# A change to a kernel

A Trainium2 kernel in raw Bass. Each change is traced through the code before it is run; then its result is given, and at the end why.

## The inputs

The reference program's inputs, by name, type and shape:

~~~text
x: float32 [64, 32, 512]
cond_128: float32 [64, 128]
fside_S_0: float32 [32]
L0_cond_W0: float32 [128, 128]
L0_cond_b0: float32 [128]
L0_cond_W1: float32 [128, 128]
L0_cond_b1: float32 [128]
L0_cond_W2: float32 [128, 8]
L0_cond_b2: float32 [8]
L0_cond_weight: float32 [8, 32, 32, 1]
L0_cond_bias_k: float32 [8, 32]
L0_ffn_W_org: float32 [512, 512]
L0_ffn_lora_down: float32 [8, 512, 64]
L0_ffn_lora_up: float32 [8, 64, 512]
L0_ffn_lora_keys: float32 [8, 128]
L0_ffn_Wq: float32 [128, 512]
L1_cond_weight: float32 [32, 8, 9]
L1_cond_c_weight: float32 [32, 128]
L1_ffn_up: float32 [16, 32, 128]
L1_ffn_down: float32 [16, 128, 32]
L1_ffn_perm: int32 [512]
~~~

## The kernel

This version passes the check below.

~~~python
from contextlib import ExitStack
import numpy as np
import concourse.bass as bass
from concourse import mybir
ALU = mybir.AluOpType
ACT = mybir.ActivationFunctionType
AX = mybir.AxisListType
F32 = mybir.dt.float32
F32R = mybir.dt.float32r
I32 = mybir.dt.int32
P = 128
B, C, L = 64, 32, 512
E, R, KD = 8, 64, 128
NK = 8
H, DH, MH = 16, 32, 128
TAPS, CG = 9, 8
PH = 4
M = L // PH
BG = P // C
NG = 2
NCH = B // (BG * NG)
TN = P * NG
CB = BG * NG
BANK = 512
TPB = BANK // TN
NL = (E * R // P) // TPB
HPB = BANK // TN
NB = H // HPB
HT = H * DH // P
HPT = P // DH
GR = 8
KR = GR // HPB
EARLY = 3
SCORE_SCALE = 1.0 / (C * float(KD) ** 0.5)
assert NCH % 2 == 0 and NG == 2 and NL == 2
TAPB = 3
PACK_A = dict(condT=B, W0=P, W1=P, W2=NK, b0=1, b1=1, cwT=C, side=C, b2=NK, ident=P)
PACK_B = dict(keysT=E, Wq=L, W3=TAPB * P, dn=H * DH)
def offsets(pack):
    at, out = 0, {}
    for name, n in pack.items():
        out[name] = (at, at + n)
        at += n
    return out, at
def adaln_ffn(nc, x, pack_a, pack_b, wK, Wt, down, up, upf, idx, out):
    col_a, width_a = offsets(PACK_A)
    col_b, width_b = offsets(PACK_B)
    ctx = ExitStack()
    with ctx:
        def sb(name, shape, dt=F32):
            return ctx.enter_context(nc.sbuf_tensor(name, shape, dt))
        def sem(name):
            return ctx.enter_context(nc.semaphore(name))
        def bank(name):
            return ctx.enter_context(nc.psum_tensor(name, [P, BANK], F32))
        ps_a = [bank("ps_a0"), bank("ps_a1")]
        ps_b = [bank("ps_b0"), bank("ps_b1")]
        ps_up = [bank("ps_up0"), bank("ps_up1")]
        ps_dn = bank("ps_dn")
        ps_c = bank("ps_c")
        pa = sb("pa", [P, width_a])
        pb = sb("pb", [P, width_b])
        def A(name):
            return pa[:, col_a[name][0]:col_a[name][1]]
        def Bp(name):
            return pb[:, col_b[name][0]:col_b[name][1]]
        wK_sb = sb("wK_sb", [NK, C * C + C])
        warm = sb("warm", [P, 2])
        stage_w = sb("stage_w", [P, 4, PH * L])
        Wt_h, Wt_l = sb("Wt_h", [P, PH, L], F32R), sb("Wt_l", [P, PH, L], F32R)
        dw_h, dw_l = sb("dw_h", [P, PH, L], F32R), sb("dw_l", [P, PH, L], F32R)
        up_h, up_l = sb("up_h", [P, PH, L], F32R), sb("up_l", [P, PH, L], F32R)
        upf_s = sb("upf_s", [P, H, MH], F32R)
        mixer = sb("mixer", [P, B // BG, P])
        mix_bias = sb("mix_bias", [P, B * C])
        conv_bias = sb("conv_bias", [P, B * C])
        kern = sb("kern", [B, C * C])
        kern_b, ctx_b = sb("kern_b", [B, C]), sb("ctx_b", [B, C])
        route = sb("route", [P, PH, E])
        h1, h2 = sb("h1", [P, B]), sb("h2", [P, B])
        lg, att = sb("lg", [B, NK]), sb("att", [B, NK])
        attT = sb("attT", [NK, B])
        stat = sb("stat", [B, 4])
        index = sb("index", [P, H + HT], I32)
        ig = index[:, 0:H]
        isc = index[:, H:H + HT]
        xs = sb("xs", [P, NG, L])
        xr = sb("xr", [P, NG, L])
        yf = sb("yf", [P, 2, L])
        y_h, y_l = sb("y_h", [P, PH, TN], F32R), sb("y_l", [P, PH, TN], F32R)
        ysum = sb("ysum", [P, PH, CB])
        sc_st = sb("sc_st", [CB, 4])
        coef_e = sb("coef_e", [CB, E])
        coef = sb("coef", [CB, E])
        coef_b = sb("coef_b", [CB, E, R])
        coefT = sb("coefT", [P, PH, CB])
        hf = sb("hf", [P, 2, TPB, TN])
        h_h, h_l = sb("h_h", [P, PH, TN], F32R), sb("h_l", [P, PH, TN], F32R)
        x1 = sb("x1", [P, NG, L])
        x1p = sb("x1p", [P, CB, M + 2])
        zf = sb("zf", [P, 2, BANK])
        z_h, z_l = sb("z_h", [P, PH, TN], F32R), sb("z_l", [P, PH, TN], F32R)
        x1T = sb("x1T", [P, PH, TN])
        gat = sb("gat", [P, GR, TN], F32R)
        act = sb("act", [P, KR, BANK])
        oT = sb("oT", [P, 2, TN])
        ztab = [nc.dram_tensor(f"ztab{n}", (2 * L, TN), F32, kind="Internal").ap() for n in range(2)]
        kern_tab = nc.dram_tensor("kern_tab", (B, C * C), F32, kind="Internal").ap()
        kern_b_tab = nc.dram_tensor("kern_b_tab", (1, B * C), F32, kind="Internal").ap()
        ctx_b_tab = nc.dram_tensor("ctx_b_tab", (1, B * C), F32, kind="Internal").ap()
        s_pa, s_pb, s_wk, s_idx = sem("pack_a_in"), sem("pack_b_in"), sem("kernels_in"), sem("index_in")
        s_wd, s_ww, s_wu, s_wf = sem("down_in"), sem("worg_in"), sem("up_in"), sem("heads_up_in")
        s_one = sem("warm_set")
        s_mz = sem("mixer_zeroed")
        s_pz = sem("pads_zeroed")
        s_cp = sem("cond_product")
        s_cg = sem("cond_gelu")
        s_dv = sem("vector_setup")
        s_ce = sem("cond_exp")
        s_kp = sem("kernel_products")
        s_kc, s_cc_b = sem("kernels_copied"), sem("context_added")
        s_kt, s_bt, s_ct_b = sem("kernels_stored"), sem("mix_bias_stored"), sem("conv_bias_stored")
        s_mx = sem("mixers_in")
        s_mb = [sem("mix_bias_in_first"), sem("mix_bias_in")]
        s_cb = sem("conv_bias_in")
        s_rp, s_rt = sem("route_product"), sem("route_set")
        s_hw, s_lw = sem("weights_high"), sem("weights_low")
        s_x = [sem(f"x_in{g}") for g in range(NG)]
        s_xc = sem("x_kept")
        s_mix, s_yf, s_yh, s_yl, s_ys = sem("mixed"), sem("y_full"), sem("y_high"), sem("y_low"), sem("y_summed")
        s_yu = sem("y_multiplied")
        s_sc, s_sm, s_se, s_sr = sem("scores"), sem("scores_max"), sem("scores_exp"), sem("scores_recip")
        s_cf, s_ct, s_cc = sem("coef_ready"), sem("coef_turned"), sem("coefT_copied")
        s_lo, s_hf, s_hh, s_hl = sem("lora_down"), sem("h_full"), sem("h_high"), sem("h_low")
        s_bu, s_x1 = sem("base_and_up"), sem("x1_ready")
        s_xp = [sem(f"x1_phases{g}") for g in range(NG)]
        s_cv, s_zf, s_zh, s_zl = sem("convolved"), sem("z_full"), sem("z_high"), sem("z_low")
        s_xt, s_xe = sem("x1_turned"), sem("x1T_copied")
        s_xo = [sem(f"x1T_out{g}") for g in range(NG)]
        s_zt = [sem(f"z_table{g}") for g in range(NG)]
        s_g = [sem(f"gathered{s}") for s in range(GR)]
        s_up, s_ga, s_dn, s_oe = sem("heads_up"), sem("activated"), sem("heads_down"), sem("oT_copied")
        s_so = [sem(f"scattered{s}") for s in range(2)]
        s_ix = sem("index_stepped")
        def before(eng, s, value):
            if not isinstance(value, int) or value > 0:
                eng.wait_ge(s, value)
        def there(j):
            return not isinstance(j, int) or 0 <= j < NCH
        block = ctx.enter_context(nc.Block())
        @block.sync
        def _(sp):
            def load_x(i, g):
                before(sp, s_mix, NG * (i - 1) + g + 1)
                before(sp, s_xc, NG * (i - 1) + g + 1)
                sp.dma_start(xs[:, g, :], x[bass.ds((i * NG + g) * P, P), :]).then_inc(s_x[g], 16)
            def phases(i, g):
                sp.wait_ge(s_x1, NG * i + g + 1)
                before(sp, s_xt, NG * (i - 1) + g + 1)
                for b in range(BG):
                    sp.dma_start(x1p[:, BG * g + b, 1:1 + M],
                                 x1[C * b:C * b + C, g, :].rearrange("c (r m) -> c r m", r=PH)).then_inc(s_xp[g], 16)
            def store_z(j, g, odd):
                if g == 0:
                    for s in range(GR):
                        before(sp, s_g[s], 16 * (H // GR) * (j - 1))
                cols = slice(P * g, P * g + P)
                sp.wait_ge(s_zh, NG * j + g + 1)
                sp.dma_start(ztab[odd][0:L, cols].rearrange("(m r) t -> m r t", r=PH),
                             z_h[:, :, cols].bitcast(F32)).then_inc(s_zt[g], 16)
                sp.wait_ge(s_zl, NG * j + g + 1)
                sp.dma_start(ztab[odd][L:2 * L, cols].rearrange("(m r) t -> m r t", r=PH),
                             z_l[:, :, cols].bitcast(F32)).then_inc(s_zt[g], 16)
                sp.wait_ge(s_xe, NG * j + g + 1)
                sp.dma_start(out[:, bass.ds(j * TN + P * g, P)].rearrange("(m r) t -> m r t", r=PH),
                             x1T[:, :, cols]).then_inc(s_xo[g], 16)
            def chunk(i, odd, more=True):
                for g in range(NG):
                    if there(i - 1):
                        store_z(i - 1, g, 1 - odd)
                    if more:
                        load_x(i + 1, g)
                for g in range(NG):
                    phases(i, g)
            sp.dma_start(pa[:, :], pack_a).then_inc(s_pa, 16)
            sp.dma_start(wK_sb[:, :], wK).then_inc(s_wk, 16)
            sp.dma_start(index[:, :], idx).then_inc(s_idx, 16)
            for g in range(NG):
                load_x(0, g)
            sp.dma_start(stage_w[:, 0, :], down).then_inc(s_wd, 16)
            sp.dma_start(pb[:, :], pack_b).then_inc(s_pb, 16)
            sp.dma_start(stage_w[:, 1, :], Wt).then_inc(s_ww, 16)
            sp.wait_ge(s_kc, 3)
            sp.dma_start(kern_tab[:, :], kern[:, :]).then_inc(s_kt, 16)
            sp.dma_start(kern_b_tab.rearrange("a (b o) -> (a b) o", b=B), kern_b[:, :]).then_inc(s_bt, 16)
            sp.wait_ge(s_mz, 1)
            sp.wait_ge(s_kt, 16)
            for q in range(BG):
                sp.dma_start(mixer[C * q:C * q + C, :, C * q:C * q + C],
                             kern_tab.rearrange("(g q) (i o) -> q i g o", q=BG, i=C)[q]).then_inc(s_mx, 16)
            sp.wait_ge(s_bt, 16)
            for s, cols in zip(s_mb, (slice(0, TN), slice(TN, B * C))):
                sp.dma_start(mix_bias[:, cols], kern_b_tab[:, cols].broadcast_to([P, cols.stop - cols.start])
                             ).then_inc(s, 16)
            sp.dma_start(stage_w[:, 2, :], up).then_inc(s_wu, 16)
            for q in range(HPT):
                sp.dma_start(stage_w[DH * q:DH * q + DH, 3, :], upf).then_inc(s_wf, 16)
            sp.wait_ge(s_cc_b, 1)
            sp.dma_start(ctx_b_tab.rearrange("a (b o) -> (a b) o", b=B), ctx_b[:, :]).then_inc(s_ct_b, 16)
            sp.wait_ge(s_ct_b, 16)
            sp.dma_start(conv_bias[:, :], ctx_b_tab.broadcast_to([P, B * C])).then_inc(s_cb, 16)
            sp.wait_ge(s_pz, 1)
            for i in range(3):
                chunk(i, i % 2)
            with sp.Fori(3, NCH - 2, 2) as i:
                chunk(i, 1)
                chunk(i + 1, 0)
            chunk(NCH - 1, 1, more=False)
            for g in range(NG):
                store_z(NCH - 1, g, 1)
            for g in range(NG):
                sp.wait_ge(s_xo[g], 16 * NCH)
            for s in range(2):
                sp.wait_ge(s_so[s], 16 * (HT // 2) * NCH)
        @block.gpsimd
        def _(pool):
            limit = pool.alloc_register("limit")
            def value(v):
                if isinstance(v, int):
                    return v
                pool.reg_mov(limit, v)
                return limit
            def gather(j, h, odd):
                free = value(NB * j + (h - GR) // HPB + 1 if h >= GR else NB * (j - 1) + (h + H - GR) // HPB + 1)
                pool.wait_ge(s_ix, 3)
                before(pool, s_up, free)
                pool.indirect_dma_start(
                    out=gat[:, h % GR, :].bitcast(F32), out_offset=None, in_=ztab[odd],
                    in_offset=bass.IndirectOffsetOnAxis(ap=ig[:, h:h + 1], axis=0),
                ).then_inc(s_g[h % GR], 16)
            def scatter(j, t):
                ready = value(HT * j + t + 1)
                pool.wait_ge(s_ix, 3)
                pool.wait_ge(s_oe, ready)
                pool.indirect_dma_start(
                    out=out.rearrange("l (c t) -> (l c) t", t=TN),
                    out_offset=bass.IndirectOffsetOnAxis(ap=isc[:, t:t + 1], axis=0),
                    in_=oT[:, t % 2, :], in_offset=None, compute_op=ALU.add,
                ).then_inc(s_so[t % 2], 16)
            def chunk(j, odd):
                for g in range(NG):
                    pool.wait_ge(s_zt[g], 32 * (j + 1))
                for h in range(GR):
                    gather(j, h, odd)
                if not isinstance(j, int) or j > 0:
                    scatter(j - 1, HT - 1)
                for h in range(GR, GR + HPT):
                    gather(j, h, odd)
                if not isinstance(j, int) or j > 0:
                    done = value(16 * (HT // 2) * j)
                    pool.wait_ge(s_ix, 3)
                    for s in range(2):
                        pool.wait_ge(s_so[s], done)
                    pool.tensor_scalar(isc[:, :], isc[:, :], 1.0, None, ALU.add).then_inc(s_ix, 1)
                    pool.wait_ge(s_ix, j + 3)
                for g in range(NG):
                    pool.wait_ge(s_xo[g], 16 * (j + 1))
                scatter(j, 0)
                for h in range(GR + HPT, H):
                    gather(j, h, odd)
                for t in range(1, HT - 1):
                    scatter(j, t)
            pool.memset(mixer[:, :, :], 0.0).then_inc(s_mz, 1)
            pool.memset(x1p[:, :, :], 0.0).then_inc(s_pz, 1)
            pool.wait_ge(s_idx, 16)
            pool.wait_ge(s_mz, 1)
            pool.wait_ge(s_pz, 1)
            for n, q in enumerate((1, 3)):
                rows = slice(DH * q, DH * q + DH)
                pool.tensor_scalar(ig[rows, :], ig[rows, :], float(L), None, ALU.add).then_inc(s_ix, 1)
                pool.wait_ge(s_ix, n + 1)
            pool.tensor_scalar(isc[:, :], isc[:, :], float(NCH), None, ALU.mult).then_inc(s_ix, 1)
            pool.wait_ge(s_ix, 3)
            chunk(0, 0)
            with pool.Fori(1, NCH - 1, 2) as j:
                chunk(j, 1)
                chunk(j + 1, 0)
            chunk(NCH - 1, 1)
            scatter(NCH - 1, HT - 1)
        @block.scalar
        def _(sc):
            def high(dst, src, s, value):
                sc.wait_ge(s, value)
                sc.copy(dst, src).then_inc(s_hw, 1)
            def y_high(i, g):
                if g == 0:
                    before(sc, s_bu, NG * (i - 1) + 1)
                else:
                    before(sc, s_yu, i)
                sc.wait_ge(s_yf, NG * i + g + 1)
                sc.copy(y_h[:, :, P * g:P * g + P],
                        yf[:, g, :].rearrange("p (r t) -> p r t", r=PH)).then_inc(s_yh, 1)
            def scores_exp(i):
                sc.wait_ge(s_sm, 2 * (i + 1))
                sc.activation(coef_e[:, :], ps_c[0:CB, 0:E], ACT.Exp, bias=sc_st[:, 1:2],
                              scale=SCORE_SCALE, accum_out=sc_st[:, 2:3]).then_inc(s_se, 1)
            def z_high(j, g):
                before(sc, s_zt[g], 32 * j)
                sc.wait_ge(s_zf, NG * j + g + 1)
                sc.copy(z_h[:, :, P * g:P * g + P].rearrange("p r (b o) -> p r b o", b=BG),
                        zf[:, g, :].rearrange("p (b r o) -> p r b o", b=BG, r=PH)).then_inc(s_zh, 1)
                before(sc, s_xo[g], 16 * j)
                sc.wait_ge(s_xt, NG * j + g + 1)
                sc.copy(x1T[:, :, P * g:P * g + P].rearrange("p r (b o) -> p r b o", b=BG),
                        ps_b[g][:, :].rearrange("p (b o r) -> p r b o", b=BG, r=PH)).then_inc(s_xe, 1)
            def h_high(i, n):
                before(sc, s_bu, NG * i)
                sc.wait_ge(s_hf, NL * i + n + 1)
                sc.copy(h_h[:, TPB * n:TPB * n + TPB, :], hf[:, n, :, :]).then_inc(s_hh, 1)
            def gelu(j, k):
                sc.wait_ge(s_up, NB * j + k + 1)
                if k >= KR:
                    sc.wait_ge(s_dn, HT * j + (k - KR) * HPB // HPT + 1)
                sc.activation(act[:, k % KR, :], ps_up[k % 2][:, :], ACT.Gelu).then_inc(s_ga, 1)
            def out_tile(j, t):
                sc.wait_ge(s_dn, HT * j + t + 1)
                before(sc, s_so[t % 2], 16 * ((HT // 2) * j + t // 2))
                sc.copy(oT[:, t % 2, :], ps_dn[:, 0:TN]).then_inc(s_oe, 1)
            def keep_x(i, g):
                sc.wait_ge(s_x[g], 16 * (i + 1))
                before(sc, s_x1, NG * (i - 1) + g + 1)
                sc.copy(xr[:, g, :], xs[:, g, :]).then_inc(s_xc, 1)
            def late_heads(j, k):
                if there(j):
                    gelu(j, k)
                    if k % 2 == 0:
                        out_tile(j, k // 2 - 1)
            def next_y(i, j):
                for g in range(NG):
                    if there(i):
                        y_high(i, g)
                    if there(j):
                        gelu(j, g)
                if there(i):
                    scores_exp(i)
                if there(j):
                    for k in range(NG, EARLY):
                        gelu(j, k)
                    out_tile(j, 0)
            def chunk(i):
                z_high(i - 1, 0)
                late_heads(i - 2, 3)
                for g in range(NG):
                    keep_x(i, g)
                h_high(i, 0)
                late_heads(i - 2, 4)
                z_high(i - 1, 1)
                late_heads(i - 2, 5)
                h_high(i, 1)
                late_heads(i - 2, 6)
                late_heads(i - 2, 7)
                if there(i - 2):
                    out_tile(i - 2, HT - 1)
                next_y(i + 1, i - 1)
            sc.wait_ge(s_one, 1)
            sc.activation(warm[:, 1:2], warm[:, 0:1], ACT.Gelu)
            sc.wait_ge(s_pa, 16)
            sc.wait_ge(s_cp, 1)
            sc.activation(h1[:, :], ps_c[:, 0:B], ACT.Gelu, bias=A("b0")).then_inc(s_cg, 1)
            sc.wait_ge(s_cp, 2)
            sc.activation(h2[:, :], ps_dn[:, 0:B], ACT.Gelu, bias=A("b1")).then_inc(s_cg, 1)
            sc.wait_ge(s_dv, 3)
            sc.activation(att[:, :], lg[:, :], ACT.Exp, bias=stat[:, 0:1],
                          accum_out=stat[:, 1:2]).then_inc(s_ce, 1)
            high(dw_h[:, :, :].rearrange("p r n -> p (r n)"), stage_w[:, 0, :], s_wd, 16)
            high(Wt_h[:, :, :].rearrange("p r n -> p (r n)"), stage_w[:, 1, :], s_ww, 16)
            for g in range(NG):
                keep_x(0, g)
            for g in range(NG):
                y_high(0, g)
            scores_exp(0)
            high(up_h[:, :, :].rearrange("p r n -> p (r n)"), stage_w[:, 2, :], s_wu, 16)
            for n in range(NL):
                h_high(0, n)
            high(upf_s[:, :, :].rearrange("p h m -> p (h m)"), stage_w[:, 3, :], s_wf, 16 * HPT)
            next_y(1, -1)
            for i in range(1, 3):
                chunk(i)
            with sc.Fori(3, NCH - 1) as i:
                chunk(i)
            chunk(NCH - 1)
            z_high(NCH - 1, 0)
            late_heads(NCH - 2, 3)
            z_high(NCH - 1, 1)
            for k in range(4, NB):
                late_heads(NCH - 2, k)
            out_tile(NCH - 2, HT - 1)
            for k in range(NB):
                gelu(NCH - 1, k)
                if k and k % 2 == 0:
                    out_tile(NCH - 1, k // 2 - 1)
            out_tile(NCH - 1, HT - 1)
        @block.vector
        def _(ve):
            def low(dst, src, high_part, n):
                ve.wait_ge(s_hw, n)
                ve.tensor_tensor(dst, src, high_part.bitcast(F32), ALU.subtract).then_inc(s_lw, 1)
            def y_full(i, g):
                ve.wait_ge(s_mix, NG * i + g + 1)
                bias = mix_bias[:, bass.ds(i * TN + P * g, P)].unsqueeze(1).broadcast_to([P, PH, P])
                ve.tensor_tensor(yf[:, g, :].rearrange("p (r t) -> p r t", r=PH),
                                 ps_a[g][:, :].rearrange("p (r t) -> p r t", r=PH), bias,
                                 ALU.add).then_inc(s_yf, 1)
                ve.wait_ge(s_yf, NG * i + g + 1)
                ve.tensor_reduce(ysum[:, :, BG * g:BG * g + BG],
                                 yf[:, g, :].rearrange("p (r b o) -> p r b o", r=PH, b=BG),
                                 AX.X, ALU.add).then_inc(s_ys, 1)
            def y_low(i, g):
                ve.wait_ge(s_yh, NG * i + g + 1)
                cols = slice(P * g, P * g + P)
                ve.tensor_tensor(y_l[:, :, cols], yf[:, g, :].rearrange("p (r t) -> p r t", r=PH),
                                 y_h[:, :, cols].bitcast(F32), ALU.subtract).then_inc(s_yl, 1)
            def scores_softmax(i):
                ve.wait_ge(s_sc, i + 1)
                ve.reduce_max(sc_st[:, 0:1], ps_c[0:CB, 0:E], AX.X).then_inc(s_sm, 1)
                ve.wait_ge(s_sm, 2 * i + 1)
                ve.tensor_scalar(sc_st[:, 1:2], sc_st[:, 0:1], -SCORE_SCALE, None, ALU.mult).then_inc(s_sm, 1)
                ve.wait_ge(s_se, i + 1)
                ve.reciprocal(sc_st[:, 3:4], sc_st[:, 2:3]).then_inc(s_sr, 1)
                ve.wait_ge(s_sr, i + 1)
                ve.tensor_scalar(coef_b[:, :, :], coef_e[:, :].unsqueeze(2).broadcast_to([CB, E, R]),
                                 sc_st[:, 3:4], None, ALU.mult).then_inc(s_cf, 1)
            def coef_turned(i):
                ve.wait_ge(s_ct, i + 1)
                ve.tensor_copy(coefT[:, :, :],
                               ps_c[:, P:P + PH * CB].rearrange("p (t b) -> p t b", t=PH)).then_inc(s_cc, 1)
            def z_full(j, g, bank=ps_a[0]):
                ve.wait_ge(s_cv, NG * j + g + 1)
                bias = conv_bias[:, bass.ds(j * TN + P * g, P)].rearrange("p (b o) -> p b o", b=BG)
                ve.tensor_tensor(zf[:, g, :].rearrange("p (b r o) -> p b r o", b=BG, r=PH),
                                 bank[:, :].rearrange("p (b r o) -> p b r o", b=BG, r=PH),
                                 bias.unsqueeze(2).broadcast_to([P, BG, PH, C]), ALU.add).then_inc(s_zf, 1)
            def z_low(j, g):
                before(ve, s_zt[g], 32 * j)
                ve.wait_ge(s_zh, NG * j + g + 1)
                ve.tensor_tensor(z_l[:, :, P * g:P * g + P].rearrange("p r (b o) -> p r b o", b=BG),
                                 zf[:, g, :].rearrange("p (b r o) -> p r b o", b=BG, r=PH),
                                 z_h[:, :, P * g:P * g + P].bitcast(F32).rearrange("p r (b o) -> p r b o", b=BG),
                                 ALU.subtract).then_inc(s_zl, 1)
            def h_full(i, n, bank=ps_a[1]):
                ve.wait_ge(s_lo, NL * i + n + 1)
                ve.wait_ge(s_cc, i + 1)
                by = coefT[:, TPB * n:TPB * n + TPB, :].unsqueeze(3).broadcast_to([P, TPB, CB, C])
                ve.tensor_tensor(hf[:, n, :, :].rearrange("p t (b o) -> p t b o", b=CB),
                                 bank[:, :].rearrange("p (t b o) -> p t b o", t=TPB, b=CB), by,
                                 ALU.mult).then_inc(s_hf, 1)
            def h_low(i, n):
                ve.wait_ge(s_hh, NL * i + n + 1)
                ve.tensor_tensor(h_l[:, TPB * n:TPB * n + TPB, :], hf[:, n, :, :],
                                 h_h[:, TPB * n:TPB * n + TPB, :].bitcast(F32), ALU.subtract).then_inc(s_hl, 1)
            def x1_sum(i, g):
                ve.wait_ge(s_bu, NG * i + g + 1)
                before(ve, s_xp[g], 16 * BG * i)
                ve.wait_ge(s_xc, NG * i + g + 1)
                ve.tensor_tensor(x1[:, g, :], ps_b[g][:, :], xr[:, g, :], ALU.add).then_inc(s_x1, 1)
            def chunk(i, more=True):
                z_full(i - 1, 0)
                z_low(i - 1, 0)
                coef_turned(i)
                h_full(i, 0)
                h_low(i, 0)
                z_full(i - 1, 1)
                z_low(i - 1, 1)
                h_full(i, 1)
                h_low(i, 1)
                sums(i, more)
            def sums(i, more=True):
                x1_sum(i, 0)
                if more:
                    for g in range(NG):
                        y_full(i + 1, g)
                    for g in range(NG):
                        y_low(i + 1, g)
                    scores_softmax(i + 1)
                x1_sum(i, 1)
            ve.memset(warm[:, :], 0.0).then_inc(s_one, 1)
            ve.wait_ge(s_cp, 3)
            ve.tensor_tensor(lg[:, :], ps_c[0:B, P:P + NK], A("b2")[0:B, :], ALU.add).then_inc(s_dv, 1)
            ve.wait_ge(s_dv, 1)
            ve.reduce_max(stat[:, 2:3], lg[:, :], AX.X).then_inc(s_dv, 1)
            ve.wait_ge(s_dv, 2)
            ve.tensor_scalar(stat[:, 0:1], stat[:, 2:3], -1.0, None, ALU.mult).then_inc(s_dv, 1)
            ve.wait_ge(s_ce, 1)
            ve.reciprocal(stat[:, 3:4], stat[:, 1:2]).then_inc(s_dv, 1)
            ve.wait_ge(s_dv, 4)
            ve.tensor_scalar(lg[:, :], att[:, :], stat[:, 3:4], None, ALU.mult).then_inc(s_dv, 1)
            ve.wait_ge(s_cp, 4)
            ve.tensor_copy(attT[:, :], ps_dn[0:NK, P:P + B]).then_inc(s_dv, 1)
            ve.wait_ge(s_kp, 1)
            ve.tensor_tensor(ctx_b[:, :], ps_up[1][0:B, 0:C], A("side")[0:B, :], ALU.add).then_inc(s_cc_b, 1)
            ve.wait_ge(s_kp, 2)
            ve.tensor_copy(kern_b[:, :], ps_up[0][0:B, 0:C]).then_inc(s_kc, 1)
            for n in range(C * C // BANK):
                ve.wait_ge(s_kp, n + 3)
                ve.tensor_copy(kern[:, BANK * n:BANK * n + BANK], ps_b[n][0:B, :]).then_inc(s_kc, 1)
            low(dw_l[:, :, :].rearrange("p r n -> p (r n)"), stage_w[:, 0, :],
                dw_h[:, :, :].rearrange("p r n -> p (r n)"), 1)
            ve.wait_ge(s_rp, 1)
            ve.tensor_copy(route[:, :, :], ps_up[0][:, P:P + PH * E].rearrange("p (r e) -> p r e", r=PH)).then_inc(s_rt, 1)
            low(Wt_l[:, :, :].rearrange("p r n -> p (r n)"), stage_w[:, 1, :],
                Wt_h[:, :, :].rearrange("p r n -> p (r n)"), 2)
            ve.wait_ge(s_mb[0], 16)
            for g in range(NG):
                y_full(0, g)
                y_low(0, g)
            scores_softmax(0)
            low(up_l[:, :, :].rearrange("p r n -> p (r n)"), stage_w[:, 2, :],
                up_h[:, :, :].rearrange("p r n -> p (r n)"), 3)
            coef_turned(0)
            for n in range(NL):
                h_full(0, n, ps_a[n])
                h_low(0, n)
            low(upf_s[2 * DH:P, :, :].rearrange("p h m -> p (h m)"), stage_w[2 * DH:P, 3, :],
                upf_s[2 * DH:P, :, :].rearrange("p h m -> p (h m)"), 4)
            ve.wait_ge(s_mb[1], 16)
            sums(0)
            ve.wait_ge(s_cb, 16)
            chunk(1)
            with ve.Fori(2, NCH - 1) as i:
                chunk(i)
            chunk(NCH - 1, more=False)
            for g in range(NG):
                z_full(NCH - 1, g, ps_a[g])
                z_low(NCH - 1, g)
        @block.tensor
        def _(pe):
            mm = pe.matmul
            def mix(i, g):
                pe.wait_ge(s_x[g], 16 * (i + 1))
                if g == 0:
                    before(pe, s_zf, NG * (i - 1))
                else:
                    before(pe, s_hf, NL * i)
                for r in range(PH):
                    last = mm(ps_a[g][:, P * r:P * r + P], xs[:, g, P * r:P * r + P],
                              mixer[:, i * NG + g, :], start=True, stop=True)
                last.then_inc(s_mix, 1)
            def scores(i):
                pe.wait_ge(s_ys, NG * (i + 1))
                before(pe, s_cc, i)
                for r in range(PH):
                    last = mm(ps_c[0:CB, 0:E], ysum[:, r, :], route[:, r, :], start=r == 0, stop=r == PH - 1)
                last.then_inc(s_sc, 1)
            def turn_coef(i):
                pe.wait_ge(s_cf, i + 1)
                for t in range(PH):
                    last = mm(ps_c[:, P + CB * t:P + CB * t + CB], coef_b[:, 2 * t:2 * t + 2, :],
                              A("ident")[0:CB, 0:CB], start=True, stop=True)
                last.then_inc(s_ct, 1)
            def conv(j, g, last_chunk=False):
                pe.wait_ge(s_xp[g], 16 * BG * (j + 1))
                bank = ps_a[g if last_chunk else 0]
                if g == 0 and not last_chunk:
                    pe.wait_ge(s_yf, NG * (j + 1) + 1)
                elif bank is ps_a[0]:
                    before(pe, s_zf, NG * j + g)
                else:
                    pe.wait_ge(s_hf, NL * (j + 1))
                for b in range(BG):
                    for k in range(TAPB):
                        last = mm(bank[:, P * b:P * b + P], x1p[:, BG * g + b, k:k + M],
                                  Bp("W3")[:, P * k:P * k + P], start=k == 0, stop=k == TAPB - 1)
                last.then_inc(s_cv, 1)
                pe.wait_ge(s_x1, NG * j + g + 1)
                for b in range(BG):
                    last = pe.transpose(ps_b[g][:, P * b:P * b + P], x1p[:, BG * g + b, 1:1 + M], A("ident"))
                last.then_inc(s_xt, 1)
            def split_product(dst, lh, ll, rh, rl, start, stop):
                mm(dst, lh, rh, start=start, stop=False)
                mm(dst, lh, rl, start=False, stop=False)
                return mm(dst, ll, rh, start=False, stop=stop)
            def lora_down(i, n, bank=ps_a[1]):
                if n == 0 or bank is ps_a[0]:
                    pe.wait_ge(s_yh, NG * (i + 1))
                    pe.wait_ge(s_yl, NG * (i + 1))
                    pe.wait_ge(s_yf, NG * (i + 1))
                elif there(i - 1):
                    pe.wait_ge(s_hf, NL * i + n)
                for t in range(TPB):
                    w = slice(P * (TPB * n + t), P * (TPB * n + t) + P)
                    for r in range(PH):
                        last = split_product(bank[:, TN * t:TN * t + TN], dw_h[:, r, w], dw_l[:, r, w],
                                             y_h[:, r, :], y_l[:, r, :], r == 0, r == PH - 1)
                last.then_inc(s_lo, 1)
            def up_head(j, h):
                k = h // HPB
                pe.wait_ge(s_g[h % GR], 16 * ((H // GR) * j + h // GR + 1))
                if h % HPB == 0 and k >= 2:
                    pe.wait_ge(s_ga, NB * j + k - 1)
                at = TN * (h % HPB)
                last = mm(ps_up[k % 2][:, at:at + TN], upf_s[:, h, :], gat[:, h % GR, :], start=True, stop=True)
                if h % HPB == HPB - 1:
                    last.then_inc(s_up, 1)
            def down_heads(j, t):
                pe.wait_ge(s_ga, NB * j + (t + 1) * HPT // HPB)
                before(pe, s_oe, HT * j + t)
                for q in range(HPT):
                    h = HPT * t + q
                    at = TN * (h % HPB)
                    last = mm(ps_dn[DH * q:DH * q + DH, 0:TN], Bp("dn")[:, DH * h:DH * h + DH],
                              act[:, (h // HPB) % KR, at:at + TN], start=True, stop=True)
                last.then_inc(s_dn, 1)
            def pair(j, k):
                if there(j):
                    for h in range(HPB * k, HPB * k + HPB):
                        up_head(j, h)
            def base_up(i, g, others=(), steps=range(2 * PH)):
                first = isinstance(i, int) and i == 0
                cols = slice(P * g, P * g + P)
                for s in steps:
                    r = s % PH
                    if s == 0 and first:
                        pe.wait_ge(s_yh, g + 1)
                        pe.wait_ge(s_yl, g + 1)
                        pe.wait_ge(s_lw, 2)
                    elif s == 0:
                        pe.wait_ge(s_xe, NG * (i - 1) + g + 1)
                    if s == PH and g == 0:
                        pe.wait_ge(s_hh, NL * (i + 1))
                        pe.wait_ge(s_hl, NL * (i + 1))
                        if first:
                            pe.wait_ge(s_lw, 3)
                    src = (y_h, y_l, Wt_h, Wt_l) if s < PH else (h_h, h_l, up_h, up_l)
                    last = split_product(ps_b[g][:, :], src[0][:, r, cols], src[1][:, r, cols],
                                         src[2][:, r, :], src[3][:, r, :], s == 0, s == 2 * PH - 1)
                    if s == 2 * PH - 1:
                        last.then_inc(s_bu, 1)
                    if s == PH - 1 and g == NG - 1:
                        last.then_inc(s_yu, 1)
                    for at, work, *which in others:
                        if at == s:
                            work(*which)
            def down(j, t):
                if there(j):
                    down_heads(j, t)
            def chunk(i, more=True):
                conv(i - 1, 0)
                pair(i - 2, 3)
                turn_coef(i)
                lora_down(i, 0)
                down(i - 2, 1)
                pair(i - 2, 4)
                conv(i - 1, 1)
                pair(i - 2, 5)
                lora_down(i, 1)
                down(i - 2, 2)
                pair(i - 2, 6)
                base_up(i, 0, [(1, pair, i - 2, 7), (4, down, i - 2, 3)])
                if more:
                    for g in range(NG):
                        mix(i + 1, g)
                after = [(1, pair, i - 1, 0), (3, pair, i - 1, 1), (6, down, i - 1, 0), (7, pair, i - 1, 2)]
                if more:
                    after.append((4, scores, i + 1))
                base_up(i, 1, after)
            pe.wait_ge(s_pa, 16)
            mm(ps_c[:, 0:B], A("W0"), A("condT"), start=True, stop=True).then_inc(s_cp, 1)
            pe.wait_ge(s_cg, 1)
            mm(ps_dn[:, 0:B], A("W1"), h1[:, :], start=True, stop=True).then_inc(s_cp, 1)
            pe.wait_ge(s_cg, 2)
            mm(ps_c[0:B, P:P + NK], h2[:, :], A("W2"), start=True, stop=True).then_inc(s_cp, 1)
            pe.wait_ge(s_dv, 5)
            pe.transpose(ps_dn[0:NK, P:P + B], lg[:, :], A("ident")[0:B, 0:B]).then_inc(s_cp, 1)
            mm(ps_up[1][0:B, 0:C], A("condT"), A("cwT"), start=True, stop=True).then_inc(s_kp, 1)
            pe.wait_ge(s_dv, 6)
            pe.wait_ge(s_wk, 16)
            mm(ps_up[0][0:B, 0:C], attT[:, :], wK_sb[:, C * C:C * C + C], start=True, stop=True).then_inc(s_kp, 1)
            for n in range(C * C // BANK):
                mm(ps_b[n][0:B, :], attT[:, :], wK_sb[:, BANK * n:BANK * n + BANK],
                   start=True, stop=True).then_inc(s_kp, 1)
            pe.wait_ge(s_pb, 16)
            pe.wait_ge(s_kc, 1)
            for r in range(PH):
                last = mm(ps_up[0][:, P + E * r:P + E * r + E], Bp("Wq")[:, P * r:P * r + P], Bp("keysT"),
                          start=True, stop=True)
            last.then_inc(s_rp, 1)
            pe.wait_ge(s_mx, 16 * BG)
            for g in range(NG):
                mix(0, g)
            base_up(0, 0, steps=range(PH))
            pe.wait_ge(s_rt, 1)
            scores(0)
            pe.wait_ge(s_lw, 1)
            lora_down(0, 0, ps_a[0])
            turn_coef(0)
            lora_down(0, 1, ps_a[1])
            base_up(0, 1, steps=range(PH))
            base_up(0, 0, steps=range(PH, 2 * PH))
            for g in range(NG):
                mix(1, g)
            base_up(0, 1, [(PH + 1, scores, 1)], range(PH, 2 * PH))
            pe.wait_ge(s_lw, 4)
            chunk(1)
            with pe.Fori(2, NCH - 1) as i:
                chunk(i)
            chunk(NCH - 1, more=False)
            conv(NCH - 1, 0, last_chunk=True)
            pair(NCH - 2, 3)
            conv(NCH - 1, 1, last_chunk=True)
            down(NCH - 2, 1)
            pair(NCH - 2, 4)
            pair(NCH - 2, 5)
            down(NCH - 2, 2)
            pair(NCH - 2, 6)
            pair(NCH - 2, 7)
            down(NCH - 2, 3)
            for k in range(NB):
                pair(NCH - 1, k)
                if k and k % 2 == 0:
                    down(NCH - 1, k // 2 - 1)
            down(NCH - 1, HT - 1)
def phased(a, axis):
    a = np.moveaxis(a, axis, -1)
    a = a.reshape(*a.shape[:-1], M, PH).swapaxes(-1, -2).reshape(*a.shape[:-1], L)
    return np.moveaxis(a, -1, axis)
def conv_blocks(w):
    out = np.zeros((C, PH, TAPB, PH, C), w.dtype)
    for o in range(C):
        rows = slice(o // CG * CG, o // CG * CG + CG)
        for rp in range(PH):
            for k in range(TAPB):
                for r in range(PH):
                    tap = PH * k + rp - r
                    if 0 <= tap < TAPS:
                        out[rows, rp, k, r, o] = w[o, :, tap]
    return out.reshape(P, TAPB * P)
def by_partition(a):
    return a.reshape(-1, P, a.shape[1]).swapaxes(0, 1).reshape(P, -1)
def kernel(**inputs):
    import concourse.bacc as bacc
    from concourse.bass_utils import run_bass_kernel_spmd
    a = {k: np.asarray(v) for k, v in inputs.items()}
    perm = a["L1_ffn_perm"]
    pack_a = [a["cond_128"].T, a["L0_cond_W0"], a["L0_cond_W1"], a["L0_cond_W2"], a["L0_cond_b0"][:, None],
              a["L0_cond_b1"][:, None], a["L1_cond_c_weight"].T, np.tile(a["fside_S_0"], (P, 1)),
              np.tile(a["L0_cond_b2"], (P, 1)), np.eye(P, dtype=np.float32)]
    pack_b = [a["L0_ffn_lora_keys"].T, phased(a["L0_ffn_Wq"], 1), conv_blocks(a["L1_cond_weight"]),
              a["L1_ffn_down"].transpose(1, 0, 2).reshape(MH, H * DH)]
    arrays = {
        "x": phased(a["x"].reshape(B * C, L), 1),
        "pack_a": np.concatenate(pack_a, 1),
        "pack_b": np.concatenate(pack_b, 1),
        "wK": np.concatenate([a["L0_cond_weight"][..., 0].swapaxes(1, 2).reshape(NK, C * C), a["L0_cond_bias_k"]], 1),
        "Wt": by_partition(phased(phased(a["L0_ffn_W_org"].T, 0), 1)),
        "down": by_partition(phased(a["L0_ffn_lora_down"].transpose(1, 0, 2).reshape(L, E * R), 0)),
        "up": by_partition(phased(a["L0_ffn_lora_up"].reshape(E * R, L), 1)),
        "upf": a["L1_ffn_up"].transpose(1, 0, 2).reshape(DH, H * MH),
        "idx": np.concatenate([np.tile(perm.reshape(H, DH).T, (HPT, 1)), perm.reshape(HT, P).T], 1),
    }
    nc = bacc.Bacc("TRN2", target_bir_lowering=False, num_devices=1)
    feed, args = {}, []
    for name, v in arrays.items():
        v = feed[f"in_{name}"] = np.ascontiguousarray(v)
        args.append(nc.dram_tensor(f"in_{name}", v.shape, mybir.dt.from_np(v.dtype), kind="ExternalInput").ap())
    args.append(nc.dram_tensor("out_t", (L, B * C), F32, kind="ExternalOutput").ap())
    adaln_ffn(nc, *args)
    r = run_bass_kernel_spmd(nc, [feed], core_ids=[0])
    return np.ascontiguousarray(r.results[0]["out_t"].T.reshape(B, C, L))
~~~

## The check

Each version is built for the chip and then run in the instruction-level simulator with its race detector on. The run must end, and the outputs must be finite and agree with the reference within bounds. A version can fail by a data race, a semaphore race, a deadlock, NaN or inf, wrong values, a read of memory that it has not written, or a refusal by the build. The simulator fills memory that was never written with NaN and refuses most reads of bytes that still belong to an earlier tile.

## Change 1, to the kernel above

~~~diff
--- before.py
+++ after.py
@@ -31,6 +31,7 @@
 GR = 8
 KR = GR // HPB
 EARLY = 3
+WARM = 3
 SCORE_SCALE = 1.0 / (C * float(KD) ** 0.5)
 assert NCH % 2 == 0 and NG == 2 and NL == 2
 TAPB = 3
@@ -71,19 +72,22 @@
         dw_h, dw_l = sb("dw_h", [P, PH, L], F32R), sb("dw_l", [P, PH, L], F32R)
         up_h, up_l = sb("up_h", [P, PH, L], F32R), sb("up_l", [P, PH, L], F32R)
         upf_s = sb("upf_s", [P, H, MH], F32R)
+        upf_x = sb("upf_x", [P, H // HPB, MH], F32R)
         mixer = sb("mixer", [P, B // BG, P])
         mix_bias = sb("mix_bias", [P, B * C])
         conv_bias = sb("conv_bias", [P, B * C])
-        kern = sb("kern", [B, C * C])
+        kern = sb("kern", [P, BANK])
         kern_b, ctx_b = sb("kern_b", [B, C]), sb("ctx_b", [B, C])
         route = sb("route", [P, PH, E])
         h1, h2 = sb("h1", [P, B]), sb("h2", [P, B])
         lg, att = sb("lg", [B, NK]), sb("att", [B, NK])
         attT = sb("attT", [NK, B])
         stat = sb("stat", [B, 4])
-        index = sb("index", [P, H + HT], I32)
+        index = sb("index", [P, H + H // HPB + HT], I32)
         ig = index[:, 0:H]
-        isc = index[:, H:H + HT]
+        ig_pair = index[:, H:H + H // HPB]
+        isc = index[:, H + H // HPB:]
+        isc_last = sb("isc_last", [P, HT], I32)
         xs = sb("xs", [P, NG, L])
         xr = sb("xr", [P, NG, L])
         yf = sb("yf", [P, 2, L])
@@ -125,6 +129,7 @@
         s_cb = sem("conv_bias_in")
         s_rp, s_rt = sem("route_product"), sem("route_set")
         s_hw, s_lw = sem("weights_high"), sem("weights_low")
+        s_hx, s_lx = sem("pairs_high"), sem("pairs_low")
         s_x = [sem(f"x_in{g}") for g in range(NG)]
         s_xc = sem("x_kept")
         s_mix, s_yf, s_yh, s_yl, s_ys = sem("mixed"), sem("y_full"), sem("y_high"), sem("y_low"), sem("y_summed")
@@ -145,6 +150,8 @@
         def before(eng, s, value):
             if not isinstance(value, int) or value > 0:
                 eng.wait_ge(s, value)
+        def pair_bank(k, q):
+            return (ps_up, ps_b)[q][k % 2]
         def there(j):
             return not isinstance(j, int) or 0 <= j < NCH
         block = ctx.enter_context(nc.Block())
@@ -190,8 +197,8 @@
             sp.dma_start(stage_w[:, 0, :], down).then_inc(s_wd, 16)
             sp.dma_start(pb[:, :], pack_b).then_inc(s_pb, 16)
             sp.dma_start(stage_w[:, 1, :], Wt).then_inc(s_ww, 16)
-            sp.wait_ge(s_kc, 3)
-            sp.dma_start(kern_tab[:, :], kern[:, :]).then_inc(s_kt, 16)
+            sp.wait_ge(s_kc, 2)
+            sp.dma_start(kern_tab.rearrange("b (h n) -> h b n", n=BANK), kern[:, :]).then_inc(s_kt, 16)
             sp.dma_start(kern_b_tab.rearrange("a (b o) -> (a b) o", b=B), kern_b[:, :]).then_inc(s_bt, 16)
             sp.wait_ge(s_mz, 1)
             sp.wait_ge(s_kt, 16)
@@ -225,29 +232,37 @@
         @block.gpsimd
         def _(pool):
             limit = pool.alloc_register("limit")
+            SET = 4
             def value(v):
                 if isinstance(v, int):
                     return v
                 pool.reg_mov(limit, v)
                 return limit
+            def gather_pair(k):
+                pool.wait_ge(s_ix, SET)
+                pool.wait_ge(s_up, NB * (NCH - 2) + (H - GR + k) // HPB + 1)
+                pool.indirect_dma_start(
+                    out=gat[:, k, :].bitcast(F32), out_offset=None, in_=ztab[1],
+                    in_offset=bass.IndirectOffsetOnAxis(ap=ig_pair[:, k:k + 1], axis=0),
+                ).then_inc(s_g[k], 16)
             def gather(j, h, odd):
                 free = value(NB * j + (h - GR) // HPB + 1 if h >= GR else NB * (j - 1) + (h + H - GR) // HPB + 1)
-                pool.wait_ge(s_ix, 3)
+                pool.wait_ge(s_ix, SET)
                 before(pool, s_up, free)
                 pool.indirect_dma_start(
                     out=gat[:, h % GR, :].bitcast(F32), out_offset=None, in_=ztab[odd],
                     in_offset=bass.IndirectOffsetOnAxis(ap=ig[:, h:h + 1], axis=0),
                 ).then_inc(s_g[h % GR], 16)
-            def scatter(j, t):
+            def scatter(j, t, index=isc):
                 ready = value(HT * j + t + 1)
-                pool.wait_ge(s_ix, 3)
+                pool.wait_ge(s_ix, SET)
                 pool.wait_ge(s_oe, ready)
                 pool.indirect_dma_start(
                     out=out.rearrange("l (c t) -> (l c) t", t=TN),
-                    out_offset=bass.IndirectOffsetOnAxis(ap=isc[:, t:t + 1], axis=0),
+                    out_offset=bass.IndirectOffsetOnAxis(ap=index[:, t:t + 1], axis=0),
                     in_=oT[:, t % 2, :], in_offset=None, compute_op=ALU.add,
                 ).then_inc(s_so[t % 2], 16)
-            def chunk(j, odd):
+            def chunk(j, odd, scatters=HT - 1):
                 for g in range(NG):
                     pool.wait_ge(s_zt[g], 32 * (j + 1))
                 for h in range(GR):
@@ -258,35 +273,48 @@
                     gather(j, h, odd)
                 if not isinstance(j, int) or j > 0:
                     done = value(16 * (HT // 2) * j)
-                    pool.wait_ge(s_ix, 3)
+                    pool.wait_ge(s_ix, SET)
                     for s in range(2):
                         pool.wait_ge(s_so[s], done)
-                    pool.tensor_scalar(isc[:, :], isc[:, :], 1.0, None, ALU.add).then_inc(s_ix, 1)
-                    pool.wait_ge(s_ix, j + 3)
+                    pool.tensor_scalar(isc, isc, 1.0, None, ALU.add).then_inc(s_ix, 1)
+                    pool.wait_ge(s_ix, j + SET)
                 for g in range(NG):
                     pool.wait_ge(s_xo[g], 16 * (j + 1))
                 scatter(j, 0)
                 for h in range(GR + HPT, H):
                     gather(j, h, odd)
-                for t in range(1, HT - 1):
+                for t in range(1, scatters):
                     scatter(j, t)
             pool.memset(mixer[:, :, :], 0.0).then_inc(s_mz, 1)
             pool.memset(x1p[:, :, :], 0.0).then_inc(s_pz, 1)
             pool.wait_ge(s_idx, 16)
             pool.wait_ge(s_mz, 1)
             pool.wait_ge(s_pz, 1)
+            pool.tensor_scalar(isc_last[:, :], isc, float(NCH), float(NCH - 1), ALU.mult, ALU.add).then_inc(s_ix, 1)
+            pool.wait_ge(s_ix, 1)
+            pool.tensor_scalar(isc, isc, float(NCH), None, ALU.mult).then_inc(s_ix, 1)
+            pool.wait_ge(s_ix, 2)
             for n, q in enumerate((1, 3)):
                 rows = slice(DH * q, DH * q + DH)
-                pool.tensor_scalar(ig[rows, :], ig[rows, :], float(L), None, ALU.add).then_inc(s_ix, 1)
-                pool.wait_ge(s_ix, n + 1)
-            pool.tensor_scalar(isc[:, :], isc[:, :], float(NCH), None, ALU.mult).then_inc(s_ix, 1)
-            pool.wait_ge(s_ix, 3)
+                low_rows = index[rows, 0:H + H // HPB]
+                pool.tensor_scalar(low_rows, low_rows, float(L), None, ALU.add).then_inc(s_ix, 1)
+                pool.wait_ge(s_ix, n + 3)
             chunk(0, 0)
-            with pool.Fori(1, NCH - 1, 2) as j:
+            with pool.Fori(1, NCH - 3, 2) as j:
                 chunk(j, 1)
                 chunk(j + 1, 0)
-            chunk(NCH - 1, 1)
-            scatter(NCH - 1, HT - 1)
+            chunk(NCH - 3, 1)
+            chunk(NCH - 2, 0, scatters=2)
+            for g in range(NG):
+                pool.wait_ge(s_zt[g], 32 * NCH)
+            for k in range(NB):
+                gather_pair(k)
+                if k % HT == HT - 1:
+                    scatter(NCH - 2, 2 + k // HT)
+            for g in range(NG):
+                pool.wait_ge(s_xo[g], 16 * NCH)
+            for t in range(HT):
+                scatter(NCH - 1, t, isc_last)
         @block.scalar
         def _(sc):
             def high(dst, src, s, value):
@@ -383,6 +411,8 @@
             for n in range(NL):
                 h_high(0, n)
             high(upf_s[:, :, :].rearrange("p h m -> p (h m)"), stage_w[:, 3, :], s_wf, 16 * HPT)
+            sc.copy(upf_x[2 * DH:P, :, :], stage_w[2 * DH:P, 3, :].rearrange("p (k h m) -> p k h m", h=HPB, m=MH)[:, :, 1, :]
+                    ).then_inc(s_hx, 1)
             next_y(1, -1)
             for i in range(1, 3):
                 chunk(i)
@@ -396,7 +426,10 @@
                 late_heads(NCH - 2, k)
             out_tile(NCH - 2, HT - 1)
             for k in range(NB):
-                gelu(NCH - 1, k)
+                for q in range(HPB):
+                    sc.wait_ge(s_up, NB * (NCH - 1) + HPB * k + q + 1)
+                    last = sc.activation(act[:, k, TN * q:TN * q + TN], pair_bank(k, q)[:, 0:TN], ACT.Gelu)
+                last.then_inc(s_ga, 1)
                 if k and k % 2 == 0:
                     out_tile(NCH - 1, k // 2 - 1)
             out_tile(NCH - 1, HT - 1)
@@ -500,9 +533,8 @@
             ve.tensor_tensor(ctx_b[:, :], ps_up[1][0:B, 0:C], A("side")[0:B, :], ALU.add).then_inc(s_cc_b, 1)
             ve.wait_ge(s_kp, 2)
             ve.tensor_copy(kern_b[:, :], ps_up[0][0:B, 0:C]).then_inc(s_kc, 1)
-            for n in range(C * C // BANK):
-                ve.wait_ge(s_kp, n + 3)
-                ve.tensor_copy(kern[:, BANK * n:BANK * n + BANK], ps_b[n][0:B, :]).then_inc(s_kc, 1)
+            ve.wait_ge(s_kp, 3)
+            ve.tensor_copy(kern[:, :], ps_b[0][:, :]).then_inc(s_kc, 1)
             low(dw_l[:, :, :].rearrange("p r n -> p (r n)"), stage_w[:, 0, :],
                 dw_h[:, :, :].rearrange("p r n -> p (r n)"), 1)
             ve.wait_ge(s_rp, 1)
@@ -522,6 +554,10 @@
                 h_low(0, n)
             low(upf_s[2 * DH:P, :, :].rearrange("p h m -> p (h m)"), stage_w[2 * DH:P, 3, :],
                 upf_s[2 * DH:P, :, :].rearrange("p h m -> p (h m)"), 4)
+            ve.tensor_tensor(upf_x[0:2 * DH, :, :],
+                             stage_w[0:2 * DH, 3, :].rearrange("p (k h m) -> p k h m", h=HPB, m=MH)[:, :, 0, :],
+                             upf_s[0:2 * DH, :, :].rearrange("p (k h) m -> p k h m", h=HPB)[:, :, 0, :].bitcast(F32),
+                             ALU.subtract).then_inc(s_lx, 1)
             ve.wait_ge(s_mb[1], 16)
             sums(0)
             ve.wait_ge(s_cb, 16)
@@ -601,6 +637,13 @@
                 last = mm(ps_up[k % 2][:, at:at + TN], upf_s[:, h, :], gat[:, h % GR, :], start=True, stop=True)
                 if h % HPB == HPB - 1:
                     last.then_inc(s_up, 1)
+            def up_pair(k):
+                pe.wait_ge(s_g[k], 16 * ((H // GR) * (NCH - 1) + 1))
+                pe.wait_ge(s_ga, NB * (NCH - 1) + k - 1)
+                for q in range(HPB):
+                    rows, bank = slice(2 * DH * q, 2 * DH * q + 2 * DH), pair_bank(k, q)
+                    mm(bank[:, 0:TN], upf_s[rows, HPB * k + q, :], gat[rows, k, :], start=True, stop=False)
+                    mm(bank[:, 0:TN], upf_x[rows, k, :], gat[rows, k, :], start=False, stop=True).then_inc(s_up, 1)
             def down_heads(j, t):
                 pe.wait_ge(s_ga, NB * j + (t + 1) * HPT // HPB)
                 before(pe, s_oe, HT * j + t)
@@ -676,14 +719,17 @@
             pe.wait_ge(s_wk, 16)
             mm(ps_up[0][0:B, 0:C], attT[:, :], wK_sb[:, C * C:C * C + C], start=True, stop=True).then_inc(s_kp, 1)
             for n in range(C * C // BANK):
-                mm(ps_b[n][0:B, :], attT[:, :], wK_sb[:, BANK * n:BANK * n + BANK],
-                   start=True, stop=True).then_inc(s_kp, 1)
+                last = mm(ps_b[0][B * n:B * n + B, :], attT[:, :], wK_sb[:, BANK * n:BANK * n + BANK],
+                          start=True, stop=True)
+            last.then_inc(s_kp, 1)
             pe.wait_ge(s_pb, 16)
             pe.wait_ge(s_kc, 1)
             for r in range(PH):
                 last = mm(ps_up[0][:, P + E * r:P + E * r + E], Bp("Wq")[:, P * r:P * r + P], Bp("keysT"),
                           start=True, stop=True)
             last.then_inc(s_rp, 1)
+            for _ in range(WARM):
+                mm(ps_dn[:, :], A("ident"), Bp("Wq"), start=True, stop=True)
             pe.wait_ge(s_mx, 16 * BG)
             for g in range(NG):
                 mix(0, g)
@@ -714,8 +760,11 @@
             pair(NCH - 2, 6)
             pair(NCH - 2, 7)
             down(NCH - 2, 3)
+            pe.wait_ge(s_hx, 1)
+            pe.wait_ge(s_lx, 1)
+            pe.wait_ge(s_xe, NG * NCH)
             for k in range(NB):
-                pair(NCH - 1, k)
+                up_pair(k)
                 if k and k % 2 == 0:
                     down(NCH - 1, k // 2 - 1)
             down(NCH - 1, HT - 1)
@@ -755,7 +804,9 @@
         "down": by_partition(phased(a["L0_ffn_lora_down"].transpose(1, 0, 2).reshape(L, E * R), 0)),
         "up": by_partition(phased(a["L0_ffn_lora_up"].reshape(E * R, L), 1)),
         "upf": a["L1_ffn_up"].transpose(1, 0, 2).reshape(DH, H * MH),
-        "idx": np.concatenate([np.tile(perm.reshape(H, DH).T, (HPT, 1)), perm.reshape(HT, P).T], 1),
+        "idx": np.concatenate([
+            np.tile(perm.reshape(H, DH).T, (HPT, 1)),
+            np.repeat(perm.reshape(H // HPB, HPB, 1, DH), 2, 2).reshape(H // HPB, P).T, perm.reshape(HT, P).T], 1),
     }
     nc = bacc.Bacc("TRN2", target_bir_lowering=False, num_devices=1)
     feed, args = {}, []
~~~

### Trace

1. The hunks in order.
 - Constants: `WARM = 3`.
 - Buffers: new `upf_x` [128, 8, 128]; `kern` becomes [128, 512]; `index` widens to 28 columns with `ig_pair`; new `isc_last`. `act` is not in this hunk.
 - Semaphores `s_hx`, `s_lx`; helper `pair_bank` over `ps_up` and `ps_b`.
 - SP: one store of `kern` through a rearranged `kern_tab`, waiting `s_kc` 2.
 - Pool: `SET = 4`, `gather_pair`, `scatter` with an index argument, `isc_last` setup, loop end moved, tail rewritten.
 - ScalarE: copy into `upf_x` upper rows; the last chunk's Gelu loop is rewritten onto `act[:, k, ...]`.
 - VectorE: one `kern` copy; subtraction into `upf_x` lower rows.
 - TensorE: `up_pair`; kernel products into halves of `ps_b[0]`; warm matmuls on `ps_dn`; tail waits.
 - Host: `idx` gains paired columns.

2. Constants by hand: TN = 256, HPB = 512/256 = 2, NB = 16/2 = 8, KR = 8/2 = 4, HT = 4, HPT = 4, NCH = 64/8 = 8.

3. Does SBUF still fit? Bytes per partition:
 - `pa` 2120, `pb` 5664, `wK_sb` 4224, `warm` 8: 12016.
 - `stage_w` 32768 and six weight splits 49152: 93936.
 - `upf_s` 8192, `upf_x` 4096, `mixer` 8192, two biases 16384: 130800.
 - `kern` 2048, `kern_b`/`ctx_b` 256, `route` 128, `h1`/`h2` 512, `lg`/`att` 64, `attT` 256, `stat` 16, `index` 112, `isc_last` 16: 134208.
 - `xs`, `xr`, `yf` 12288, `y_h`/`y_l` 8192, `ysum` through `coefT` 2384: 157072.
 - `hf` 4096, `h_h`/`h_l` 8192, `x1` 4096, `x1p` 4160, `zf` 4096, `z_h`/`z_l` 8192: 189904.
 - `x1T` 4096, `gat` 8192, `act` 8192, `oT` 2048: 212432.
 The Trainium skill's SBUF page gives about 208 KiB usable, 212992 bytes. The margin is a few hundred bytes, and rounding each tensor to 32 bytes costs 112. It fits, tightly.

4. Is `kern` whole before its store? TensorE writes partitions 0 to 63 and 64 to 127 of `ps_b[0]`, both `start=True`, in different quadrants, so the clears do not meet. `last.then_inc(s_kp, 1)` makes `s_kp` 3, and the copy waits 3. `s_kc` reaches 2 (`kern_b`, `kern`), which is what SP waits for. The target has dims [2, 64, 512] against source [128, 512]. Element order agrees: partition 64h + b goes to half h of row b. Whether the builder accepts the unequal ranks is not stated in the Trainium skill; this stays a small open risk.

5. Warm matmuls: `mm(ps_dn[:, :], A("ident"), Bp("Wq"))` reads packs waited for by `s_pa` and `s_pb`. The last reader of `ps_dn` is the `attT` copy, which raises `s_dv` to 6, and TensorE already waited on 6. `down_heads` later starts fresh with `start=True`. Closed.

6. Index setup. `isc_last` is raw*8 + 7 at `s_ix` 1, read before `isc` is scaled; `isc` is scaled at 2; rows 32..63 and 96..127 of 24 columns gain L at 3 and 4. `SET` is 4. In chunk j the step raises `s_ix` to j + 4 and waits for exactly that. `Fori(1, 5, 2)` covers chunks 1 to 4, then 5 and 6 follow. Chunk 7 uses `isc_last`, so it needs no seventh step. Closed.

7. Pair data. Host order is (head in pair, repeat, 32), so rows 0:32 and 32:64 hold head 2k from the high and low tables, rows 64:128 head 2k+1. For q = 0, `upf_s` rows 0:64 are high weights and `upf_x` holds stage minus high. For q = 1, `upf_s` rows 64:128 were overwritten with the low part and `upf_x` holds the copied high part. Both terms add up to the full product. TensorE waits `s_hx` 1 and `s_lx` 1, and the vector subtraction follows the `s_hw` 4 wait in `low`. Closed.

8. Gather slots. `gather_pair(0)` waits `s_up` 48 + 4 + 1 = 53: pair 4 of chunk 6, which read heads 8 and 9. k = 3 waits 54; k = 7 waits 56. Each slot's last reader is covered. `s_g[k]` reaches 16*15 with this gather, which `up_pair` waits for. Scatters (6,2) and (6,3) come after k = 3 and k = 7, so each semaphore still gets 16 increments of 16 over the run. Closed.

9. Banks in `up_pair`. k = 0 uses `ps_up[0]` and `ps_b[0]`; k = 2 reuses them and waits `s_ga` 56 + 1, the Gelu of pair 0. `s_xe` 16 covers the transpose copies out of both `ps_b` banks. `s_up` rises twice per pair: after pair k, half q, it is 56 + 2k + q + 1, which is ScalarE's wait. Closed.

10. The Gelu destination. The new loop is `for k in range(NB):` with `sc.activation(act[:, k, TN * q:TN * q + TN], pair_bank(k, q)[:, 0:TN], ACT.Gelu)`. Are there NB slots in `act`? The allocation, untouched, is `act = sb("act", [P, KR, BANK])`, four slots. Trips: k = 0 slot 0, k = 3 slot 3, k = 4 slot 4, k = 7 slot 7. Valid slots are 0 to 3. The old helper used `k % KR`; the new line drops the modulo.

11. Could the reader agree with eight slots? `down_heads` still reads `act[:, (h // HPB) % KR, at:at + TN]`. For t = 2, h = 8, it reads slot 0, while pair 4 went to slot 4. So even if the out-of-range index were let through, heads 8 to 15 would be computed from heads 0 to 7.

12. What lies past the end? `act` is 4 * 2048 = 8192 bytes. Slot 4 starts at byte 8192, outside the tensor. If allocated in sequence, the next is `oT`, 2048 bytes, which the Pool scatters read; slots 5 to 7 pass beyond byte 212432, and slot 5 alone passes 212992. The removed `sc.wait_ge(s_dn, ...)` for k >= KR would be needed only for reuse modulo 4, so it is a second fault only under that reading.

13. Weighing: the access to slots 4 to 7 is certain on every schedule, since `k` is a Python constant. It is met when the scalar block is built, or at its first write if indexing is unchecked. Stale head data and an unordered write over `oT` would come only after it. Ahead of it stands only the uncertain rank mismatch of step 4. The forecast is an out-of-bounds access to `act` at k = 4.

Verdict before the run: it reads memory that it has not written, or goes out of bounds (chance of passing: 3 in 100).

### Result

The version was refused by the build.

~~~text
IndexError: index 4 for dimension 1 is out of range [0, 4) for [128, 4, 512]. Note bass does not support negative indexing.
  line 817, in kernel: adaln_ffn(nc, *args)
  line 318, in adaln_ffn: @block.scalar
  line 431, in _: last = sc.activation(act[:, k, TN * q:TN * q + TN], pair_bank(k, q)[:, 0:TN], ACT.Gelu)
~~~

## Trying a fix

Step 10 found this fault: index 4 is k = KR, and range [0, 4) of [128, 4, 512] is `act`'s KR slots. The repair needs `k % KR` and, because that reuses slots, the dropped `s_dn` wait; NB slots would exceed step 3's margin.

~~~diff
--- before.py
+++ after.py
@@ -427,7 +427,9 @@
             out_tile(NCH - 2, HT - 1)
             for k in range(NB):
+                if k >= KR:
+                    sc.wait_ge(s_dn, HT * (NCH - 1) + (k - KR) * HPB // HPT + 1)
                 for q in range(HPB):
                     sc.wait_ge(s_up, NB * (NCH - 1) + HPB * k + q + 1)
-                    last = sc.activation(act[:, k, TN * q:TN * q + TN], pair_bank(k, q)[:, 0:TN], ACT.Gelu)
+                    last = sc.activation(act[:, k % KR, TN * q:TN * q + TN], pair_bank(k, q)[:, 0:TN], ACT.Gelu)
                 last.then_inc(s_ga, 1)
                 if k and k % 2 == 0:
~~~

Slots now match `down_heads`. Pairs 4 and 5 wait `s_dn` 29, pairs 6 and 7 wait 30. TensorE issues `down(7, 0)` after `up_pair(2)` and `down(7, 1)` after `up_pair(4)`; they need `s_ga` 58 and 60, from pairs 0 to 3, so no wait cycle forms. No space is added. The sync and gpsimd blocks built before the refusal, which eases step 4's risk; the vector and tensor blocks and the simulation remain untested. Chance of passing: 87 in 100.

The patched version passed the check.

The run confirms that the patched version builds and passes the check; it was not run on a chip. The patch cures the fault and gives up no overlap or part of the change. The try says that the repair needs "the dropped `s_dn` wait", but that wait is not needed: `out_tile(NCH - 1, 0)` and `out_tile(NCH - 1, 1)` already wait for 29 and 30 before the Gelus that reuse those slots. The modulo alone was not run.

## Why change 1 failed

A constant index must lie inside the dimension of the tensor that it indexes, and the build tests it where the slice is made. The rule comes from the message. Before the change, `gelu` wrote `act[:, k % KR, :]`, and its `s_dn` wait for `k >= KR` stated the slot-reuse condition that the `out_tile` waits earlier in the scalar stream already met.

On a chip. The build refuses this version, so no program exists and nothing reaches a chip.

The trace in hindsight. Steps 10 and 11 reached the cause and the mismatch with the reader. The error is in step 13: it says the access is "met when the scalar block is built, or at its first write if indexing is unchecked", then forecasts an out-of-bounds access instead of a refusal. The first branch was the right one: `act[:, k, ...]` uses a Python integer on a tensor whose shape is known during construction, so a check can act without a run.

Step 4's unequal ranks, `kern_tab.rearrange("b (h n) -> h b n", n=BANK)` against `kern[:, :]`, were no fault; the patched version keeps them, and the traceback lies in the later scalar block. Step 12 is false where it names the dropped `s_dn` wait as a second fault under modulo reuse: the `s_dn` waits inside `out_tile` at `k` = 2 and `k` = 4 already cover the reuse. The patched version restores that wait, but the order does not depend on it.

To carry over. When a helper is inlined into a rewritten loop, compare each constant index with the allocated dimension, carry over its modulo, and either carry over its slot-reuse wait or find an earlier wait in the same stream that covers it. A Python-integer index past the shape is a build refusal here, not a run-time access.
